# A change to a kernel

A Trainium2 kernel in raw Bass. Each change is traced through the code before it is run; then its result is given, and at the end why.

## The inputs

The reference program's inputs, by name, type and shape:

~~~text
x: float32 [3327, 128]
adj: float32 [3327, 3327]
L0_gnn_W: float32 [128, 128]
L0_gnn_b: float32 [128]
L1_gnn_cmt_weight: float32 [4096, 1]
L1_gnn_W: float32 [128, 128]
L1_gnn_a1: float32 [128, 1]
L1_gnn_a2: float32 [128, 1]
L2_gnn_node_weight: float32 [256, 128]
L2_gnn_node_bias: float32 [128]
L2_gnn_edge_weight: float32 [128, 128]
L2_gnn_edge_bias: float32 [128]
L3_gnn_gat_W: float32 [3, 128, 128]
L3_gnn_gat_a: float32 [3, 256, 1]
L3_gnn_edge_Wih: float32 [384, 128]
L3_gnn_edge_Whh: float32 [384, 128]
L3_gnn_edge_bih: float32 [384]
L3_gnn_edge_bhh: float32 [384]
L3_gnn_node_Wih: float32 [384, 128]
L3_gnn_node_Whh: float32 [384, 128]
L3_gnn_node_bih: float32 [384]
L3_gnn_node_bhh: float32 [384]
~~~

## The kernel

This version passes the check below. Parts that the changes do not touch are left out, as marked.

~~~python
from contextlib import ExitStack
import concourse.bass as bass
from concourse import mybir
from concourse.alu_op_type import AluOpType as ALU
ACT = mybir.ActivationFunctionType
AX = mybir.AxisListType
F32, BF16, F16, I8, I32 = (mybir.dt.float32, mybir.dt.bfloat16, mybir.dt.float16, mybir.dt.int8, mybir.dt.int32)
N, F = 3327, 128
P = 128
TILES = -(-N // P)
NP = TILES * P
GROUPS = TILES // 2
PAIRS = GROUPS // 2
GW = 2 * P
CHUNKS = GROUPS
CW = 2 * GW
# ... lines 17 to 23 left out
BLOCKS = [(o, min(MAX_WIDTH, NP - o)) for o in range(0, NP, MAX_WIDTH)]
G3 = 3 * F
VR = 6 * HEADS
def program(nc, d, out):
    ctx = ExitStack()
    with ctx:
        def sb(name, shape, dt=F32):
            return ctx.enter_context(nc.sbuf_tensor(name, shape, dt))
        def sem(name):
            return ctx.enter_context(nc.semaphore(name))
        x = sb("x", [P, TILES, F])
        y = sb("y", [P, TILES, F])
        xT = sb("xT", [P, NP])
        es = sb("es", [P, TILES, F])
        ebc = sb("ebc", [P, NP])
        shared = sb("shared", [P, NP])
        x16 = shared[:].bitcast(F16).rearrange("p (t k f) -> p t k f", t=TILES, k=2)
# ... lines 41 to 47 stand in the diff
        mask = qt[:, :, 0:CW // 2].bitcast(F16)
        nmask = qt[:, :, CW // 2:CW].bitcast(F16)
        ub = sb("ub", [P, 2, GW])
        upb = work[:, 0:2 * GW].rearrange("p (a n) -> p a n", a=2)
        unb = work[:, 2 * GW:4 * GW].rearrange("p (a n) -> p a n", a=2)
        stage = sb("stage", [P, 2, GW])
        hstage = sb("hstage", [P, 2, GW])
        gstage = sb("gstage", [P, 2, 2, VR], BF16)
        nstage = sb("nstage", [P, 2, 2, VR], BF16)
        hb = sb("hb", [P, 2, F])
        ident = sb("ident", [P, P])
        identb = sb("identb", [P, P], BF16)
        nident = sb("nident", [P, P], I8)
        ones = sb("ones", [P, P])
        sel = sb("sel", [VR, 2 * HEADS, P])
        bd = es[:].bitcast(I8)[:, 0:TILES // 4 + 1].rearrange("p a f -> p (a f)")[:, 0:NP].rearrange("p (t c) -> p t c", c=P)
        wrep = sb("wrep", [P, P])
        W0 = sb("W0", [P, F])
        W1 = sb("W1", [P, F])
        W1T = sb("W1T", [P, F])
        a1 = sb("a1", [P, 2])
        w12 = sb("w12", [P, 2])
        W2 = sb("W2", [P, 3, F])
        gW = sb("gW", [P, HEADS, F])
        gWT = sb("gWT", [P, HEADS, F])
        wk = sb("wk", [P, F])
# ... lines 74 to 78 left out
        gb = sb("gb", [P, 2, 4, F])
        gs = sb("gs", [P, TILES, VR + VR // 2], BF16)
        b0 = sb("b0", [P, F])
        b2 = sb("b2", [P, F])
        stats = sb("stats", [P, TILES, 6])
        cols = sb("cols", [P, 16, TILES])
        rs, sd, D, dg, mn, nf1, zs, std, rstd, ndg, npos, fin, mean, var, diff, nneg = (cols[:, k, :] for k in range(16))
        m2 = sb("m2", [P, 2, 2])
        um = sb("um", [P, 2, 2])
        nm = sb("nm", [P, 2, 2])
        rz = sb("rz", [P, 2, 2])
        row = sb("row", [1, 4])
        flag = sb("flag", [1, 4], I32)
# ... lines 92 to 103 stand in the diff
            return ps[:, 4 + 2 * par:6 + 2 * par, :]
        xT_kept = nc.dram_tensor("xT_kept", [P, NP], F32, kind="Internal").ap()
        ncodes = nc.dram_tensor("ncodes", [GROUPS, P, 2, NP], I8, kind="Internal").ap()
        codes = nc.dram_tensor("codes", [GROUPS, P, 2, NP], I8, kind="Internal").ap()
        weights_in = sem("weights_in")
        consts = sem("consts")
        wprod = sem("wprod")
        wprod_out = sem("wprod_out")
        nat_in = [sem("nat_in0"), sem("nat_in1")]
        coded = sem("coded")
        code_out = [sem("code_out0"), sem("code_out1")]
        summed = sem("summed")
        diag_prod = sem("diag_prod")
        diag_done = sem("diag_done")
        diag_out = sem("diag_out")
        small = sem("small")
        flag_row = sem("flag_row")
        flag_ready = sem("flag_ready")
        ring_in = [sem(f"ring_in{c}") for c in range(CHUNKS)]
        ring_free = sem("ring_free")
# ... lines 124 to 129 stand in the diff
        mask_done = sem("mask_done")
        u_done = sem("u_done")
        u_out = sem("u_out")
        z_done = sem("z_done")
        z_out = sem("z_out")
        y_done = sem("y_done")
        st_done = sem("st_done")
# ... lines 137 to 172 left out
        sync_passed = sem("sync_passed")
# ... lines 174 to 227 left out
        def groups(eng, body):
            body(0, 0, 0)
            body(1, 1, 0)
            with eng.Fori(0, (GROUPS - 3) // 2) as i:
                body(i * 2 + 2, 0, i + 1)
                body(i * 2 + 3, 1, i + 1)
            body(GROUPS - 1, 0, GROUPS // 2)
        def is_(g, k):
            return isinstance(g, int) and g == k
        def either(eng, section):
            eng.wait_ge(flag_ready, 1)
# ... lines 239 to 243 left out
        def passed(eng, s):
            eng.sem_inc(s, 1)
        def ge(eng, s, value):
            if not isinstance(value, int) or value > 0:
                eng.wait_ge(s, value)
        @block.sync
        def _(sp):
            k = [(x[:], d["x"])]
            k += [(dst[:], d[name]) for dst, name in ((W0, "W0"), (W1, "W1"), (W1T, "W1T"), (a1, "a12"), (W2, "W2"),
                                                      (gW, "gW"), (gWT, "gWT"), (ga, "ga"), (gru, "gru"))]
            k += [(b0[:], d["b0"].to_broadcast([P, F])), (hb[:, 0], d["b2"][0:1].to_broadcast([P, F])),
                  (hb[:, 1], d["b2"][1:2].to_broadcast([P, F]))]
            for e in range(2):
                k += [(gb[:, e, 0:3].rearrange("p a f -> p (a f)"), d["gbi"][e:e + 1].to_broadcast([P, G3])),
                      (stage[:, e], d["gbh"][e:e + 1, 0:2 * F].to_broadcast([P, 2 * F])),
                      (gb[:, e, 3], d["gbh"][e:e + 1, 2 * F:].to_broadcast([P, F]))]
            assert 16 * len(k) == W_ALL
            for dst, src in k:
                sp.dma_start(dst, src).then_inc(weights_in, 16)
            def nat_load(g, par):
                sp.dma_start(Pb[:, par], d["adj"][g]).then_inc(nat_in[par], 16)
            def nat(g, par, n):
                if not is_(g, 0) and not is_(g, GROUPS - 1):
                    sp.wait_ge(diag_done, g)
                    passed(sp, sync_passed)
# ... lines 269 to 277 stand in the diff
            def ring_group(pas, g, free, before):
                for c in range(CHUNKS):
                    sp.wait_ge(free, before + c + 1)
                    if c == 0 or pas == 3:
                        passed(sp, sync_passed)
                    sp.dma_start(ring[:, c], d["adjT"][g, :, c]).then_inc(ring_in[c], 16)
            def ring_pass(pas):
                with sp.Fori(0, GROUPS) as g:
                    ring_group(pas, g, ring_free, (g + pas * GROUPS) * CHUNKS)
            def code_load(unit, g, par):
# ... lines 288 to 295 stand in the diff
            ring_pass(1)
            for par in range(2):
                sp.wait_ge(code_in[par], 16 * USES[par])
            with sp.Fori(0, GROUPS) as g:
                for tt in range(2):
                    sp.dma_start(codes[bass.ds(g, 1), :, tt, bass.ds(g * GW + tt * P, P)].rearrange("o p c -> (o p) c"),
                                 bd[:, bass.ds(g * 2 + tt, 1), :].rearrange("p o c -> p (o c)")).then_inc(diag_out, 16)
            ring_pass(2)
            sp.wait_ge(diag_out, 16 * TILES)
            sp.wait_ge(gru_done, GROUPS)
            sp.wait_ge(ring_free, CHUNKS * (3 * GROUPS + 1))
            sp.sem_inc(ring_free_v, CHUNKS)
            def heads(negative):
                if negative:
                    sp.sem_inc(ncode_out, 16)
                    with sp.Fori(0, GROUPS) as g:
                        sp.wait_ge(ncoded, g * 2 + 2)
                        passed(sp, sync_passed)
                        sp.dma_start(Pb[:, 0], d["adj"][bass.ds(g, 1)].rearrange("o p a n -> (o p) a n")).then_inc(ncode_in, 16)
                        sp.wait_ge(ncoded, g * 2 + 4)
                        passed(sp, sync_passed)
                        sp.dma_start(ncodes[bass.ds(g, 1)].rearrange("o p a n -> (o p) a n"), code[:, 0]).then_inc(ncode_out, 16)
# ... lines 318 to 320 left out
                with sp.Fori(0, HEADS) as k:
                    def head_group(g, par, n):
                        if is_(g, 0):
                            code_load(k + 1, 0, 0)
                        if not is_(g, GROUPS - 1):
                            code_load(k + 1, g + 1, 1 - par)
                        if negative:
                            for tt in range(2):
                                for b, (o_, w) in enumerate(BLOCKS):
# ... lines 330 to 332 left out
                                    elif is_(g, 0) and tt == 0:
                                        sp.wait_ge(s_done, (k + 1) * TILES)
                                    else:
                                        sp.wait_ge(nstep, (t - 1) * NSTEPS + 2 * (b + NB - 4) + 3)
                                    passed(sp, sync_passed)
                                    sp.dma_start(nblock[:, (b + tt * NB) % 4, 0:w],
                                                 ncodes[bass.ds(g, 1), :, tt, o_:o_ + w].rearrange("o p w -> (o p) w")
                                                 ).then_inc(nblock_in[(b + tt * NB) % 4], 16)
                        ring_group(3, g, ring_free_v, (k * GROUPS + g) * CHUNKS)
                    groups(sp, head_group)
                if negative:
                    sp.wait_ge(s_done, (HEADS + 1) * TILES)
                    sp.dma_start(xT[:], xT_kept).then_inc(spilled, 16)
                    sp.wait_ge(spilled, 32)
                sp.sem_inc(xT_back, 1)
            either(sp, heads)
            full = N // P
            sp.wait_ge(x_done, 4 * TILES)
# ... lines 351 to 354 left out
        def _(pool):
            g_ = nc.gpsimd
            g_.memset(ones[:], 1.0).then_inc(consts, 1)
            pool.wait_ge(consts, 1)
            g_.affine_select(out=ident[:], in_=ones[:], compare_op=ALU.is_equal, fill=0.0, base=0,
                             pattern=[[-1, P]], channel_multiplier=1).then_inc(consts, 1)
            for k in range(2 * HEADS):
                g_.affine_select(out=sel[:, k], in_=ones[0:VR], compare_op=ALU.is_ge, fill=0.0, base=-3 * k,
                                 pattern=[[0, P]], channel_multiplier=1).then_inc(consts, 1)
            pool.wait_ge(consts, 2 + 2 * HEADS)
            for k in range(2 * HEADS):
                g_.affine_select(out=sel[:, k], in_=sel[:, k], compare_op=ALU.is_ge, fill=0.0, base=3 * k + 2,
# ... lines 367 to 379 stand in the diff
                if not is_(g, 0):
                    pool.wait_ge(z_done, 2 + 3 * GROUPS + g - 1)
                g_.tensor_copy(hstage[:, par], xT[:, bass.ds(g * GW, GW)])
                g_.tensor_tensor(stage[:, par].rearrange("p (a f) -> p a f", a=2), x[:, bass.ds(g * 2, 2)],
                                 ndg[:, bass.ds(g * 2, 2), None].to_broadcast([P, 2, F]), ALU.mult)
                g_.tensor_tensor(gstage[:, par], gs[:, bass.ds(g * 2, 2), 0:VR],
                                 npos[:, bass.ds(g * 2, 2), None].to_broadcast([P, 2, VR]), ALU.mult)
                op = g_.tensor_tensor(nstage[:, par], gs[:, bass.ds(g * 2, 2), VR // 2:],
                                      nneg[:, bass.ds(g * 2, 2), None].to_broadcast([P, 2, VR]), ALU.mult)
                op.then_inc(staged, 1)
            groups(pool, stage_l3)
            pool.wait_ge(diag_out, 16 * TILES)
            g_.memset(es[:], 0.0).then_inc(es_zero, 1)
            with pool.Fori(0, HEADS) as k:
                pool.wait_ge(z_done, 2 + (k + 4) * GROUPS)
                g_.tensor_copy(wk[:], gW[:, bass.ds(k, 1)].rearrange("p o f -> p (o f)"))
                g_.tensor_copy(selk[:, 1], sel[:, bass.ds(k + HEADS, 1)].rearrange("p o f -> p (o f)"))
                g_.tensor_copy(selk[:, 0], sel[:, bass.ds(k, 1)].rearrange("p o f -> p (o f)")).then_inc(wk_in, 1)
            pool.wait_ge(z_out, 2 + 7 * GROUPS)
            pool.wait_ge(xT_back, 1)
            def stage_gru(g, par, n):
                if not is_(g, 0):
                    pool.wait_ge(u_done, 7 * GROUPS + g - 1)
                g_.tensor_copy(stage[:, par].rearrange("p (a f) -> p a f", a=2),
                               es[:, bass.ds(g * 2, 2)]).then_inc(staged, 1)
                if not is_(g, 0):
                    pool.wait_ge(z_done, 2 + 7 * GROUPS + g - 1)
                g_.tensor_copy(hstage[:, par], xT[:, bass.ds(g * GW, GW)]).then_inc(hstaged, 1)
            groups(pool, stage_gru)
# ... lines 409 to 418 stand in the diff
            def turn_copies(first):
                for b, (o_, w) in enumerate(BLOCKS):
                    act.wait_ge(turned, first + b + 1)
                    A_(xT[:, o_:o_ + w], ps[:, b % 4, 0:w], ACT.Copy).then_inc(xT_done, 1)
            def score_copies(before):
                for b, (o_, w) in enumerate(BLOCKS):
                    act.wait_ge(e_done, before + b + 1)
                    A_(ebc[:, o_:o_ + w], ps[:, 4 + b % 2, 0:w], ACT.Copy, scale=1 / CODE).then_inc(e_out, 1)
            def sums(g, par, n):
# ... lines 428 to 440 stand in the diff
            act.wait_ge(small, F1_READY)
            def copy_chunk1(g, par, c):
                act.wait_ge(t_done, g * CHUNKS + c + 1)
                ge(act, mm_done, four_places.earlier(0, g, par, c))
                A_(four_places.sbuf(par, c), four_places.psum(par, c), ACT.Copy).then_inc(q_done_s, 1)
            def shift(g, par, tt):
                t = g * 2 + tt
                act.wait_ge(s_done, t + 1)
                f = nf1[:, bass.ds(t, 1)]
                A_(um[:, par, tt:tt + 1], m2[:, par, tt:tt + 1], ACT.Identity, bias=f)
                A_(Pb[:, par, tt], Pb[:, par, tt], ACT.Identity, bias=f).then_inc(shifted, 1)
            def prob(g, par, tt):
                t = g * 2 + tt
                act.wait_ge(leaky, t + 1)
                A_(Pb[:, par, tt], Pb[:, par, tt], ACT.Exp, bias=nm[:, par, tt:tt + 1], scale=-1.0,
                   accum_out=zs[:, bass.ds(t, 1)]).then_inc(p_done, 1)
            def probs(g, par, n):
                if is_(g, 0):
# ... lines 459 to 465 left out
                if not is_(g, 1):
                    copy_u(1, g - 2, par).then_inc(u_out, 1)
# ... lines 468 to 473 left out
            groups(act, probs)
            copy_u(1, GROUPS - 2, 1).then_inc(u_out, 1)
            for c in SCALAR_COPIES:
                copy_chunk1(GROUPS - 1, 0, c)
            copy_u(1, GROUPS - 1, 0).then_inc(u_out, 1)
            roots(1)
            def copies2(g, par, n):
                copy_u(2, g, par)
                A_(upb[:, par], UP(par), ACT.Copy).then_inc(u_out, 1)
# ... lines 483 to 485 left out
            def gru_tanh(e, g, w):
                act.wait_ge(pre_done, e * GROUPS + g + 1)
                A_(w.pre, w.pre, ACT.Tanh, scale=0.5).then_inc(th_done, 1)
            def gru_cand(e, g, w):
                act.wait_ge(cand_done, e * GROUPS + g + 1)
                A_(w.n, w.cand, ACT.Tanh).then_inc(n_done, 1)
            def copies3(g, par, n):
# ... lines 493 to 495 left out
                copy_u(3, g, par)
                A_(V[:, bass.ds(g * GW, GW)], UP(par)[0:VR], ACT.Copy).then_inc(u_out, 1)
            groups(act, copies3)
            gru_tanh(0, GROUPS - 1, one_space)
            gru_cand(0, GROUPS - 1, one_space)
            with act.Fori(0, HEADS) as k:
                act.wait_ge(s_done, (k + 1) * TILES)
                score_copies((k + 1) * NB)
                def head_probs(g, par, n):
                    for tt in range(2):
                        act.wait_ge(s_done, (k + 1) * TILES + g * 2 + tt + 1)
                        A_(Pb[:, par, tt], Pb[:, par, tt], ACT.Exp, bias=m2[:, par, tt:tt + 1], scale=-1.0,
                           accum_out=zs[:, bass.ds(g * 2 + tt, 1)]).then_inc(p_done, 1)
                    if not is_(g, 0):
                        copy_u(k + 4, g - 1, 1 - par).then_inc(u_out, 1)
                groups(act, head_probs)
                copy_u(k + 4, GROUPS - 1, 0).then_inc(u_out, 1)
            def copies4(g, par, n):
                copy_u(7, g, par, scale=1.0 / HEADS).then_inc(u_out, 1)
                if not (is_(g, 0) or is_(g, 1)):
                    gru_cand(1, g - 2, two_spaces[par])
                if not is_(g, 0):
                    gru_tanh(1, g - 1, two_spaces[1 - par])
            groups(act, copies4)
            gru_cand(1, GROUPS - 2, two_spaces[1])
            gru_tanh(1, GROUPS - 1, two_spaces[0])
            gru_cand(1, GROUPS - 1, two_spaces[0])
            roots(3)
        @block.tensor
        def _(pe):
            mm = nc.tensor.matmul
            pe.sem_inc(z_done, 2)
            pe.wait_ge(weights_in, W_ALL)
            mm(ps[:, 7, 0:2], lhsT=W1T[:], rhs=a1[:], start=True, stop=True)
# ... lines 530 to 538 stand in the diff
                for tt in range(2):
                    for k, (u, w) in enumerate(mats(par)):
                        last = mm(Z(par)[:, tt], lhsT=u[:, tt * P:(tt + 1) * P], rhs=w, start=(k == 0),
                                  stop=(k == len(mats(par)) - 1))
                last.then_inc(z_done, 1)
            def u_finished(count):
                pe.wait_ge(ring_free, (count + 1) * CHUNKS)
                pe.sem_inc(u_done, 1)
            def turn(first, before):
                for b, (o_, w) in enumerate(BLOCKS):
                    pe.wait_ge(x_done, first + (o_ + w) // P)
                    if b >= 4:
                        pe.wait_ge(xT_done, before + b - 3)
                    for q in range(w // P):
                        last = nc.tensor.transpose(ps[:, b % 4, q * P:(q + 1) * P], x[:, o_ // P + q], ident[:])
                    last.then_inc(turned, 1)
            def scores(weight, src, before, ready=None):
                for b, (o_, w) in enumerate(BLOCKS):
                    if ready is not None:
                        pe.wait_ge(xT_done, ready + b + 1)
# ... lines 559 to 582 stand in the diff
                    k = (base + g) * CHUNKS + c
                    if c == 0:
                        pe.wait_ge(p_done, (base + g) * 2 + 2)
                    wait_bank(pe, unit, g, par, c, places)
                    for jj in range(2):
                        for tt in range(2):
                            last = nc.tensor.transpose(places.psum(par, c)[:, (2 * jj + tt) * P:(2 * jj + tt + 1) * P],
                                                       Pb[:, par, tt, (2 * c + jj) * P:(2 * c + jj + 1) * P], ident[:])
                    last.then_inc(t_done, 1)
                def use_chunk(g, par, c):
                    wait_copied(pe, unit, g, c)
                    for jj in range(2):
                        last = mm(UA(par), lhsT=x[:, 2 * c + jj], rhs=places.sbuf(par, c)[:, jj * GW:(jj + 1) * GW],
                                  start=(c == 0 and jj == 0), stop=(c == CHUNKS - 1 and jj == 1))
                    last.then_inc(mm_done, 1)
                    if c == CHUNKS - 1:
                        pe.wait_ge(mm_done, (base + g + 1) * CHUNKS)
                        pe.sem_inc(u_done, 1)
                def body(g, par, n):
                    for c in range(CHUNKS):
# ... lines 603 to 605 left out
                        elif not is_(g, 0):
                            use_chunk(g - 1, 1 - par, CHUNKS - places.lag + c)
                        if c == 5 and not is_(g, 0):
                            product(seq, g - 1, 1 - par, lambda q: [(ub[:, q], w)])
                groups(pe, body)
                for c in range(CHUNKS - places.lag, CHUNKS):
                    use_chunk(GROUPS - 1, 0, c)
                product(seq, GROUPS - 1, 0, lambda q: [(ub[:, q], w)])
            turn(0, 0)
            pe.wait_ge(small, WREP_READY)
            scores(wrep[:], xT, 0, ready=0)
            for t in range(TILES):
                last = mm(ps[:, 6, t:t + 1], lhsT=xT[:, t * P:(t + 1) * P], rhs=w12[:, 0:1], start=True, stop=True)
            last.then_inc(cols_done, 1)
            attention(1, 0, W1[:], four_places)
            pe.wait_ge(x_done, 2 * TILES)
            pe.wait_ge(small, X16_READY)
            def layer2(negative):
# ... lines 624 to 629 left out
                def dense2(g, par, n):
                    for c in range(CHUNKS):
                        pe.wait_ge(ring_in[c], (g + 1 + GROUPS) * 16)
                        pe.wait_ge(mask_done, g * CHUNKS + c + 1)
                        for jj in range(2):
                            cut = slice(jj * GW, (jj + 1) * GW)
                            first, final = (c == 0 and jj == 0), (c == CHUNKS - 1 and jj == 1)
                            for to, m in ((UP(par), mask), (UN(par), nmask))[:1 + negative]:
                                for k in range(2):
                                    mm(to, lhsT=x16[:, 2 * c + jj, k], rhs=m[:, (c + par) % 2, cut],
                                       start=first and k == 0, stop=final and k == 1)
                            last = mm(UA(par), lhsT=x[:, 2 * c + jj], rhs=ring[:, c, cut], start=first, stop=final)
                        last.then_inc(ring_free, 1)
                        if c == 1 and not is_(g, 0):
                            product2(g - 1, 1 - par)
                    u_finished(GROUPS + g + 1)
                groups(pe, dense2)
                product2(GROUPS - 1, 0)
            either(pe, layer2)
            turn(2 * TILES, NB)
            for t in range(TILES):
                if t % 4 == 0:
                    pe.wait_ge(xT_done, NB + t // 4 + 1)
                last = mm(ps[:, 6, 6 * t:6 * t + 6], lhsT=xT[:, t * P:(t + 1) * P],
                          rhs=v6[:].rearrange("p a k -> p (a k)"), start=True, stop=True)
            last.then_inc(cols_done, 1)
            pe.wait_ge(small, GS_READY)
            def gate_products(seq, e, g, par):
                pe.wait_ge(u_out, seq * GROUPS + g + 1)
                pe.wait_ge(z_out, seq * GROUPS + g + (2 if is_(g, 0) else 1))
                for tt in range(2):
                    cut = slice(tt * P, (tt + 1) * P)
                    gt = GT(par)[:, tt]
                    mm(gt[:, G3:4 * F], lhsT=hstage[:, par, cut], rhs=gru[:, 2 * e + 1, 2 * F:], start=True, stop=True)
                    mm(gt[:, 2 * F:G3], lhsT=ub[:, par, cut], rhs=gru[:, 2 * e, 2 * F:], start=True, stop=True)
                    mm(gt[:, 0:2 * F], lhsT=ub[:, par, cut], rhs=gru[:, 2 * e, 0:2 * F], start=True, stop=False)
                    last = mm(gt[:, 0:2 * F], lhsT=hstage[:, par, cut], rhs=gru[:, 2 * e + 1, 0:2 * F], start=False,
                              stop=True)
                last.then_inc(z_done, 1)
            def layer3(negative):
                masked = ((mask, 0, gstage), (nmask, VR // 2, nstage))[:1 + negative]
# ... lines 671 to 677 stand in the diff
                                    mm(UP(par)[0:VR, cut], lhsT=diagonal[:, par, tt], rhs=identb[:], start=False, stop=False)
                                mm(UA(par)[:, cut], lhsT=stage[:, par, cut], rhs=ident[:], start=False, stop=False)
                        pe.wait_ge(ring_in[c], (g + 1 + 2 * GROUPS) * 16)
                        pe.wait_ge(mask_done, (GROUPS + g) * CHUNKS + c + 1)
                        for jj in range(2):
                            cut = slice(jj * GW, (jj + 1) * GW)
                            first, final = (c == 0 and jj == 0), (c == CHUNKS - 1 and jj == 1)
                            for m, at, _ in masked:
                                mm(UP(par)[0:VR], lhsT=gs[:, 2 * c + jj, at:at + VR], rhs=m[:, (c + par) % 2, cut],
                                   start=first and at == 0, stop=final and m is masked[-1][0])
                            last = mm(UA(par), lhsT=x[:, 2 * c + jj], rhs=ring[:, c, cut], start=first, stop=final)
                        last.then_inc(ring_free, 1)
                        if c == 1 and not is_(g, 0):
                            gate_products(3, 0, g - 1, 1 - par)
                    u_finished(2 * GROUPS + g + 1)
                groups(pe, dense3)
# ... lines 694 to 696 left out
            def heads(negative):
                with pe.Fori(0, HEADS) as k:
                    pe.wait_ge(wk_in, k + 1)
                    scores(selk[:, 0], V, (k + 1) * NB)
                    if negative:
                        pe.wait_ge(e_out, (k + 2) * NB)
                        for b, (o_, w) in enumerate(BLOCKS):
                            if b >= 2:
                                pe.wait_ge(em_out, k * NB + b - 1)
                            mm(ps[:, 4 + b % 2, 0:w], lhsT=selk[:, 1], rhs=V[:, o_:o_ + w], start=True,
                               stop=True).then_inc(em_done, 1)
# ... lines 708 to 714 stand in the diff
                last.then_inc(u_done, 1)
                if not is_(g, 0):
                    pe.wait_ge(hstaged, g)
                    gate_products(7, 1, g - 1, 1 - par)
            pe.wait_ge(z_out, 2 + 7 * GROUPS)
            groups(pe, node)
            pe.wait_ge(hstaged, GROUPS)
            gate_products(7, 1, GROUPS - 1, 0)
        @block.vector
        def _(ve):
            v = nc.vector
            steps = [0]
            def step(ins):
                ins.then_inc(small, 1)
                steps[0] += 1
                ve.wait_ge(small, steps[0])
            ve.sem_inc(z_out, 2)
            step(v.memset(epsc[:], EPS))
            ve.wait_ge(weights_in, W_ALL)
            ve.wait_ge(consts, CONSTS)
            step(v.tensor_tensor(b2[:], hb[:, 0], hb[:, 1], ALU.add))
            step(v.tensor_tensor(gb[:, :, 0:2].rearrange("p e a f -> p e (a f)"),
                                 gb[:, :, 0:2].rearrange("p e a f -> p e (a f)"), stage[:], ALU.add))
            ve.wait_ge(wprod, 1)
            step(v.tensor_copy(w12[:], ps[:, 7, 0:2]))
# ... lines 740 to 749 stand in the diff
                    op = v.tensor_tensor(hb[:, tt], Pb[:, par, tt, bass.ds(g * GW + tt * P, P)], ident[:], ALU.mult)
                op.then_inc(diag_prod, 1)
                ve.wait_ge(coded, g + 1)
                for tt in range(2):
                    v.tensor_tensor(bd[:, bass.ds(g * 2 + tt, 1)].rearrange("p o c -> p (o c)"),
                                    code[:, par, tt, bass.ds(g * GW + tt * P, P)], nident[:], ALU.min)
                ve.wait_ge(diag_prod, g + 1)
                v.tensor_reduce(dg[:, bass.ds(g * 2, 2)], hb[:], AX.X, ALU.add).then_inc(diag_done, 1)
            groups(ve, scan)
            ve.wait_ge(diag_done, GROUPS)
            step(v.tensor_reduce(fin[:, 0:1], mn[:, :], AX.X, ALU.min))
            check(steps[0], MIN_READY)
            step(v.tensor_scalar(ndg[:, :], dg[:, :], -1.0, None, ALU.mult))
# ... lines 763 to 781 stand in the diff
                for tt in range(2):
                    op = v.bn_stats(tile(stats, g * 2 + tt), tile(y, g * 2 + tt))
                op.then_inc(st_done, 1)
            def residual(seq, layer, g):
                ve.wait_ge(z_out, 2 + seq * GROUPS + g + 1)
                v.tensor_tensor(y[:, bass.ds(g * 2, 2)], hb[:], x[:, bass.ds(g * 2, 2)], ALU.add).then_inc(y_done, 1)
                statistics(layer, g)
            def norm(layer):
                ve.wait_ge(st_done, (layer + 1) * GROUPS)
                a, b = stats[:, :, 1], stats[:, :, 4]
                v.tensor_tensor(mean[:, :], a, b, ALU.add)
                v.tensor_tensor(var[:, :], stats[:, :, 2], stats[:, :, 5], ALU.add)
                step(v.tensor_tensor(diff[:, :], a, b, ALU.subtract))
# ... lines 795 to 801 stand in the diff
                                    ALU.mult).then_inc(x_done, 1)
            def finish0(g, par, n):
                ve.wait_ge(z_done, 2 + g + 1)
                for tt in range(2):
                    op = v.scalar_tensor_tensor(hb[:, tt], Z(par)[:, tt], column(D, g * 2 + tt), b0[:], ALU.mult, ALU.add)
                op.then_inc(z_out, 1)
                ve.wait_ge(z_out, 2 + g + 1)
                v.scalar_tensor_tensor(y[:, bass.ds(g * 2, 2)], hb[:], 0.0, x[:, bass.ds(g * 2, 2)], ALU.max,
                                       ALU.add).then_inc(y_done, 1)
                statistics(0, g)
            groups(ve, finish0)
            norm(0)
            def attention(unit, times_A, finish, negative=False):
                base = unit * GROUPS
                places = two_places if negative else four_places
                own = range(CHUNKS) if times_A else VECTOR_COPIES
                def negative_scores(g, par, tt):
                    t = ((unit - 1) * GROUPS + g) * 2 + tt
                    for b, (o_, w) in enumerate(BLOCKS):
# ... lines 821 to 824 left out
                        tmp = stage[:].rearrange("p a n -> p (a n)")[:, 0:w]
                        v.scalar_tensor_tensor(tmp, nblock[:, q, 0:w], -CODE, xT[:, o_:o_ + w], ALU.mult,
                                               ALU.subtract).then_inc(nstep, 1)
                        ve.wait_ge(nstep, t * NSTEPS + 2 * b + 2)
                        v.tensor_tensor(Pb[:, par, tt, o_:o_ + w], Pb[:, par, tt, o_:o_ + w], tmp, ALU.min).then_inc(nstep, 1)
                        ve.wait_ge(nstep, t * NSTEPS + 2 * b + 3)
                    v.tensor_reduce(m2[:, par, tt:tt + 1], Pb[:, par, tt], AX.X, ALU.min).then_inc(s_done, 1)
                def score(g, par, n, tt):
# ... lines 833 to 835 left out
                    if is_(g, 0) and tt == 0 and times_A:
                        ve.wait_ge(e_leaky, unit * NB)
                    passed(ve, vector_passed)
                    v.tensor_tensor_reduce(Pb[:, par, tt], code[:, par, tt], ebc[:], -CODE, 3e38, ALU.add, ALU.min,
                                           m2[:, par, tt:tt + 1]).then_inc(nstep if negative else s_done, 1)
                    if negative:
                        ve.wait_ge(nstep, ((unit - 1) * TILES + g * 2 + tt) * NSTEPS + 1)
# ... lines 843 to 850 left out
                def copy_chunk(g, par, c):
# ... lines 852 to 854 left out
                    dst, src = places.sbuf(par, c), places.psum(par, c)
                    if times_A:
                        ve.wait_ge(ring_in[c], ((unit - 1) * GROUPS + g + 1 + 3 * GROUPS) * 16)
# ... lines 858 to 861 left out
                    if times_A:
                        wait_copied(ve, unit, g, c)
                        ve.sem_inc(ring_free_v, 1)
# ... lines 865 to 893 left out
            def finish1(g, par):
                ve.wait_ge(z_done, 2 + GROUPS + g + 1)
                ge(ve, rz_done, g)
                v.reciprocal(rz[:, par], zs[:, bass.ds(g * 2, 2)]).then_inc(rz_done, 1)
# ... lines 898 to 904 left out
            ve.wait_ge(x_done, 2 * TILES)
# ... lines 906 to 908 left out
            def masks(pas, g, par, c, negative):
                k = (pas * GROUPS + g) * CHUNKS + c
                ve.wait_ge(ring_in[c], (g + 1 + pas * GROUPS) * 16)
                ve.wait_ge(ring_free, k + CHUNKS - 1)
                if negative:
                    v.tensor_scalar(nmask[:, (c + par) % 2], ring[:, c], 0.0, None, ALU.is_lt)
                v.tensor_scalar(mask[:, (c + par) % 2], ring[:, c], 0.0, None, ALU.is_gt).then_inc(mask_done, 1)
# ... lines 916 to 921 left out
            def layer2(negative):
                def copy_un(g, par):
                    if negative:
                        ve.wait_ge(u_done, 2 * GROUPS + g + 1)
# ... lines 926 to 949 left out
            def gru_a(seq, e, g, par, w, before):
                ve.wait_ge(z_done, 2 + seq * GROUPS + g + 1)
                ge(ve, gru_done, before)
                bias = gb[:, e].rearrange("p a f -> p (a f)")
# ... lines 954 to 956 left out
                v.tensor_tensor(w.pre, gt[:, :, 0:2 * F], b_(0, 2 * F), ALU.add).then_inc(pre_done, 1)
                v.tensor_tensor(w.hn, gt[:, :, G3:4 * F], b_(G3, 4 * F), ALU.add)
                v.tensor_tensor(w.inn, gt[:, :, 2 * F:G3], b_(2 * F, G3), ALU.add).then_inc(z_out, 1)
            def gru_b(seq, e, g, w):
                k = e * GROUPS + g
                ve.wait_ge(th_done, k + 1)
                ve.wait_ge(z_out, 2 + seq * GROUPS + g + 1)
                v.scalar_tensor_tensor(w.rh, w.pre[:, :, 0:F], 1.0, w.hn, ALU.add, ALU.mult).then_inc(gv, 1)
                ve.wait_ge(gv, k * 4 + 1)
                v.scalar_tensor_tensor(w.cand, w.rh, 0.5, w.inn, ALU.mult, ALU.add).then_inc(cand_done, 1)
            def gru_c(e, g, w, base):
                k = e * GROUPS + g
                ve.wait_ge(n_done, k + 1)
                v.tensor_tensor(w.hm, x[:, bass.ds(g * 2, 2)], w.n, ALU.subtract).then_inc(gv, 1)
                ve.wait_ge(gv, k * 4 + 2)
                v.scalar_tensor_tensor(w.rh, w.pre[:, :, F:2 * F], 1.0, w.hm, ALU.add, ALU.mult).then_inc(gv, 1)
                ve.wait_ge(gv, k * 4 + 3)
                v.scalar_tensor_tensor(w.hn, w.rh, 0.5, w.n, ALU.mult, ALU.add).then_inc(gv, 1)
# ... lines 975 to 996 left out
            def heads(negative):
                if negative:
                    ve.sem_inc(ncoded, 2)
                    with ve.Fori(0, GROUPS) as g:
                        ve.wait_ge(ncode_in, (g + 1) * 16)
                        ve.wait_ge(ncode_out, g * 16 + 16)
                        v.tensor_scalar(code[:, 0], Pb[:, 0], 0.0, NO_EDGE, ALU.is_ge, ALU.mult).then_inc(ncoded, 1)
# ... lines 1004 to 1009 left out
                with ve.Fori(0, HEADS) as k:
# ... lines 1011 to 1014 left out
                    if negative:
                        for b, (o_, w) in enumerate(BLOCKS):
                            ve.wait_ge(em_done, k * NB + b + 1)
                            v.tensor_copy(xT[:, o_:o_ + w], ps[:, 4 + b % 2, 0:w]).then_inc(em_out, 1)
# ... lines 1019 to 1023 left out
                    def finish_head(g, par):
                        ve.wait_ge(z_done, 2 + (k + 4) * GROUPS + g + 1)
                        ve.wait_ge(rz_done, (k + 1) * GROUPS + g)
                        v.reciprocal(rz[:, par], zs[:, bass.ds(g * 2, 2)]).then_inc(rz_done, 1)
                        ve.wait_ge(rz_done, (k + 1) * GROUPS + g + 1)
                        for tt in range(2):
                            op = v.scalar_tensor_tensor(tile(es, g * 2 + tt), Z(par)[:, tt], rz[:, par, tt:tt + 1],
                                                        tile(es, g * 2 + tt), ALU.mult, ALU.add)
# ... lines 1032 to 1034 left out
            def node_stats(g):
                ve.wait_ge(gru_done, GROUPS + g + 1)
                passed(ve, vector_passed)
# ... lines 1038 to 1040 left out
            def body4(g, par, n):
                early = is_(g, 0) or is_(g, 1)
                if not early:
                    gru_c(1, g - 2, two_spaces[par], y)
                if not is_(g, 0):
# ... lines 1046 to 1049 left out
            groups(ve, body4)
            gru_c(1, GROUPS - 2, two_spaces[1], y)
            gru_b(7, 1, GROUPS - 1, two_spaces[0])
            node_stats(GROUPS - 2)
            gru_c(1, GROUPS - 1, two_spaces[0], y)
            node_stats(GROUPS - 1)
            norm(3)
def check(got, want):
# ... lines 1058 to 1066 stand in the diff
    from concourse.bass_utils import run_bass_kernel_spmd
    def get(name):
        return np.asarray(inputs[name])
    pad = NP - N
    adj = np.pad(get("adj"), ((0, pad), (0, pad)))
    xin = np.pad(get("x"), ((0, pad), (0, 0)))
    heads = get("L3_gnn_gat_W")
    arrays = {
        "adj": adj.reshape(GROUPS, 2, P, NP).transpose(0, 2, 1, 3),
        "adjT": adj.T.reshape(CHUNKS, 2, P, GROUPS, GW).transpose(3, 2, 0, 1, 4).reshape(GROUPS, P, CHUNKS, CW),
        "x": xin.reshape(TILES, P, F).transpose(1, 0, 2),
        "W0": get("L0_gnn_W"),
        "b0": get("L0_gnn_b")[None],
# ... lines 1080 to 1082 left out
        "W2": np.stack([get("L2_gnn_edge_weight"), get("L2_gnn_node_weight")[:F], get("L2_gnn_node_weight")[F:]], axis=1),
# ... lines 1084 to 1086 left out
        "ga": get("L3_gnn_gat_a").reshape(HEADS, 2, F).transpose(2, 0, 1),
# ... lines 1088 to 1095 left out
    out = nc.dram_tensor("out", (N, F), F32, kind="ExternalOutput").ap()
    program(nc, d, out)
    return run_bass_kernel_spmd(nc, [arrays], core_ids=[0]).results[0]["out"]
~~~

## The check

Each version is built for the chip and then run in the instruction-level simulator with its race detector on. The run must end, and the outputs must be finite and agree with the reference within bounds. A version can fail by a data race, a semaphore race, a deadlock, NaN or inf, wrong values, a read of memory that it has not written, or a refusal by the build. The simulator fills memory that was never written with NaN and refuses most reads of bytes that still belong to an earlier tile.

## Change 1, to the kernel above

~~~diff
--- before.py
+++ after.py
@@ -41,7 +41,6 @@
         V = shared[0:VR, :]
         ring = sb("ring", [P, CHUNKS, CW])
         Pb = sb("Pb", [P, 2, 2, NP])
-        xs = Pb[:, 0, 0, :].rearrange("p (t f) -> p t f", f=F)
         code = sb("code", [P, 2, 2, NP], I8)
         work = code[:].rearrange("p a b n -> p (a b n)").bitcast(F32)
         qt = sb("qt", [P, 2, CW])
@@ -92,12 +91,14 @@
         ps = ctx.enter_context(nc.psum_tensor("ps", [P, 8, MAX_WIDTH], F32))
         def UA(par):
             return ps[:, par, 0:GW]
+        def U0(g):
+            return ps[:].rearrange("p b n -> p (b n)")[:, bass.ds(g * GW, GW)]
         def UP(par):
             return ps[:, 2 + par, 0:GW]
         def UN(par):
             return ps[:, 4 + par, 0:GW]
         def Z(par):
-            return ps[:, 6 + par, 0:GW].rearrange("p (a f) -> p a f", a=2)
+            return ps[:, 7, par * GW:(par + 1) * GW].rearrange("p (a f) -> p a f", a=2)
         def TB(k):
             return ps[:, 2 + k, :]
         def GT(par):
@@ -124,6 +125,8 @@
         ring_free_v = sem("ring_free_v")
         code_in = [sem("code_in0"), sem("code_in1")]
         root = sem("root")
+        sd_done = sem("sd_done")
+        D_done = sem("D_done")
         xs_done = sem("xs_done")
         staged = sem("staged")
         hstaged = sem("hstaged")
@@ -269,9 +272,14 @@
                     sp.wait_ge(summed, g * 2)
                     passed(sp, sync_passed)
                     nat_load(g + 1, 1 - par)
+                for q in range(GROUPS):
+                    sp.wait_ge(ring_free, g * GROUPS + q + 1)
+                    passed(sp, sync_passed)
+                    sp.dma_start(ring[:, q], d["adjT"][q, :, g]).then_inc(ring_in[q], 16)
                 sp.wait_ge(coded, g + 1)
                 passed(sp, sync_passed)
                 sp.dma_start(codes[g], code[:, par]).then_inc(code_out[par], 16)
+            sp.sem_inc(ring_free, CHUNKS)
             nat_load(0, 0)
             nat_load(1, 1)
             groups(sp, nat)
@@ -288,8 +296,6 @@
                 ge(sp, s_done, (unit * GROUPS + g) * 2 if is_(g, 0) else (unit * GROUPS + g - 1) * 2)
                 passed(sp, sync_passed)
                 sp.dma_start(code[:, par], codes[g]).then_inc(code_in[par], 16)
-            sp.sem_inc(ring_free, CHUNKS)
-            ring_pass(0)
             for par in range(2):
                 sp.wait_ge(code_out[par], 16 * USES[par])
             groups(sp, lambda g, par, n: code_load(0, g, par))
@@ -367,13 +373,6 @@
                                  pattern=[[0, P]], channel_multiplier=-1).then_inc(consts, 1)
             g_.tensor_copy(identb[:], ident[:]).then_inc(consts, 1)
             g_.tensor_scalar(nident[:], ident[:], NO_EDGE, 0.0, ALU.mult, ALU.add).then_inc(consts, 1)
-            pool.wait_ge(xs_done, TILES)
-            def stage_x(g, par, n):
-                if not is_(g, 0):
-                    ge(pool, u_done, g - 1)
-                g_.tensor_copy(stage[:, par].rearrange("p (a f) -> p a f", a=2),
-                               xs[:, bass.ds(g * 2, 2)]).then_inc(staged, 1)
-            groups(pool, stage_x)
             pool.wait_ge(xT_done, 2 * NB)
             pool.wait_ge(small, GS_READY)
             def stage_l3(g, par, n):
@@ -409,10 +408,10 @@
         @block.scalar
         def _(act):
             A_ = nc.scalar.activation
-            def copy_u(seq, g, par, scale=1.0):
+            def copy_u(seq, g, par, scale=1.0, src=None):
                 act.wait_ge(u_done, seq * GROUPS + g + 1)
                 act.wait_ge(z_done, seq * GROUPS + g + (2 if is_(g, 0) else 1))
-                return A_(ub[:, par], UA(par), ACT.Copy, scale=scale)
+                return A_(ub[:, par], UA(par) if src is None else src, ACT.Copy, scale=scale)
             def roots(layer):
                 act.wait_ge(mv_done, layer + 1)
                 A_(std[:, :], var[:, :], ACT.Sqrt, bias=epsc[:], scale=1 / F).then_inc(root, 1)
@@ -428,13 +427,12 @@
                 act.wait_ge(nat_in[par], (n + 1) * 16)
                 for tt in range(2):
                     ge(act, summed, g * 2 + tt)
-                    A_(ps[:].rearrange("p a b -> p (a b)")[:, 0:NP], Pb[:, par, tt], ACT.Copy,
-                       accum_out=rs[:, bass.ds(g * 2 + tt, 1)]).then_inc(summed, 1)
+                    A_(ebc[:], Pb[:, par, tt], ACT.Copy, accum_out=rs[:, bass.ds(g * 2 + tt, 1)]).then_inc(summed, 1)
+                act.wait_ge(summed, g * 2 + 2)
+                A_(sd[:, bass.ds(g * 2, 2)], rs[:, bass.ds(g * 2, 2)], ACT.Sqrt, bias=ones[:, 0:1]).then_inc(sd_done, 1)
+            act.wait_ge(consts, 1)
             groups(act, sums)
-            act.wait_ge(summed, TILES)
-            act.wait_ge(consts, 1)
-            A_(sd[:, :], rs[:, :], ACT.Sqrt, bias=ones[:, 0:1]).then_inc(root, 1)
-            groups(act, lambda g, par, n: copy_u(0, g, par).then_inc(u_out, 1))
+            groups(act, lambda g, par, n: copy_u(0, g, par, src=U0(g)).then_inc(u_out, 1))
             roots(0)
             turn_copies(0)
             score_copies(0)
@@ -530,9 +528,7 @@
             for k in range(HEADS):
                 last = mm(ps[:, 7, 2 + 2 * k:4 + 2 * k], lhsT=gWT[:, k], rhs=ga[:, k], start=True, stop=True)
             last.then_inc(wprod, 1)
-            pe.wait_ge(small, MIN_READY)
             pe.wait_ge(consts, CONSTS)
-            mm(ps[0:1, 7, 128:256], lhsT=fin[:, 0:1], rhs=ident[:], start=True, stop=True).then_inc(flag_row, 1)
             def product(seq, g, par, mats):
                 pe.wait_ge(u_out, seq * GROUPS + g + 1)
                 pe.wait_ge(z_out, seq * GROUPS + g + (2 if is_(g, 0) else 1))
@@ -559,24 +555,28 @@
                     ge(pe, e_out, before + b - 1)
                     mm(ps[:, 4 + b % 2, 0:w], lhsT=weight, rhs=src[:, o_:o_ + w], start=True,
                        stop=True).then_inc(e_done, 1)
-            pe.wait_ge(xs_done, TILES)
             def dense0(g, par, n):
-                for c in range(CHUNKS):
-                    if c == CHUNKS - 1:
-                        pe.wait_ge(staged, g + 1)
+                pe.wait_ge(xs_done, g + 1)
+                for q in range(0, GROUPS, 2):
+                    wide = min(2, GROUPS - q)
+                    if q == GROUPS - 1:
                         for tt in range(2):
-                            mm(UA(par)[:, tt * P:(tt + 1) * P], lhsT=stage[:, par, tt * P:(tt + 1) * P], rhs=ident[:],
+                            mm(U0(g)[:, tt * P:(tt + 1) * P], lhsT=stage[:, par, tt * P:(tt + 1) * P], rhs=ident[:],
                                start=False, stop=False)
-                    pe.wait_ge(ring_in[c], (g + 1) * 16)
+                    for k in range(wide):
+                        pe.wait_ge(ring_in[q + k], (g + 1) * 16)
                     for jj in range(2):
-                        last = mm(UA(par), lhsT=xs[:, 2 * c + jj], rhs=ring[:, c, jj * GW:(jj + 1) * GW],
-                                  start=(c == 0 and jj == 0), stop=(c == CHUNKS - 1 and jj == 1))
-                    last.then_inc(ring_free, 1)
-                    if c == 1 and not is_(g, 0):
-                        product(0, g - 1, 1 - par, lambda q: [(ub[:, q], W0[:])])
-                u_finished(g + 1)
+                        last = mm(ps[:, q // 2, 0:wide * GW].rearrange("p (a n) -> p a n", a=wide),
+                                  lhsT=stage[:, par, jj * P:(jj + 1) * P], rhs=ring[:, q:q + wide, jj * GW:(jj + 1) * GW],
+                                  start=(is_(g, 0) and jj == 0), stop=(is_(g, GROUPS - 1) and jj == 1))
+                    last.then_inc(ring_free, wide)
             groups(pe, dense0)
-            product(0, GROUPS - 1, 0, lambda q: [(ub[:, q], W0[:])])
+            pe.wait_ge(ring_free, (GROUPS + 1) * CHUNKS)
+            pe.sem_inc(u_done, GROUPS)
+            pe.wait_ge(small, MIN_READY)
+            mm(ps[0:1, 7, 2 * P:3 * P], lhsT=fin[:, 0:1], rhs=ident[:], start=True, stop=True).then_inc(flag_row, 1)
+            pe.wait_ge(flag_ready, 1)
+            groups(pe, lambda g, par, n: product(0, g, par, lambda q: [(ub[:, q], W0[:])]))
             def attention(seq, unit, w, places):
                 base = unit * GROUPS
                 def turn_chunk(g, par, c):
@@ -671,7 +671,7 @@
                 def dense3(g, par, n):
                     for c in range(CHUNKS):
                         if c == CHUNKS - 1:
-                            pe.wait_ge(staged, GROUPS + g + 1)
+                            pe.wait_ge(staged, g + 1)
                             for tt in range(2):
                                 cut = slice(tt * P, (tt + 1) * P)
                                 for _, _, diagonal in masked:
@@ -708,7 +708,7 @@
                     attention(k + 4, k + 1, wk[:], two_places if negative else four_places)
             either(pe, heads)
             def node(g, par, n):
-                pe.wait_ge(staged, 2 * GROUPS + g + 1)
+                pe.wait_ge(staged, GROUPS + g + 1)
                 for tt in range(2):
                     cut = slice(tt * P, (tt + 1) * P)
                     last = nc.tensor.transpose(UA(par)[:, cut], stage[:, par, cut], ident[:])
@@ -740,10 +740,25 @@
             step(v.tensor_scalar(wrep[:], ones[:], w12[:, 1:2], None, ALU.mult))
             check(steps[0], WREP_READY)
             step(v.tensor_copy(v6[:], ps[:, 7, 2:2 + 2 * HEADS].rearrange("p (k a) -> p a k", a=2)))
+            def tile(a, t):
+                return a[:, bass.ds(t, 1)].rearrange("p o f -> p (o f)")
+            def column(a, t):
+                return a[:, bass.ds(t, 1)]
+            def column2(a, g):
+                return a[:, bass.ds(g * 2, 2)]
             def scan(g, par, n):
                 ve.wait_ge(nat_in[par], (n + 1) * 16)
                 ge(ve, diag_done, g)
                 v.tensor_reduce(mn[:, bass.ds(g * 2, 2)], Pb[:, par], AX.X, ALU.min)
+                ve.wait_ge(sd_done, g + 1)
+                v.reciprocal(column2(D, g), column2(sd, g)).then_inc(D_done, 1)
+                ve.wait_ge(D_done, g + 1)
+                if not (is_(g, 0) or is_(g, 1)):
+                    ve.wait_ge(ring_free, g * GROUPS)
+                for tt in range(2):
+                    op = v.tensor_scalar(stage[:, par, tt * P:(tt + 1) * P], tile(x, g * 2 + tt), column(D, g * 2 + tt),
+                                         None, ALU.mult)
+                op.then_inc(xs_done, 1)
                 ge(ve, code_out[par], n * 16)
                 v.tensor_scalar(code[:, par], Pb[:, par], 0.0, NO_EDGE, ALU.is_le, ALU.mult).then_inc(coded, 1)
                 for tt in range(2):
@@ -763,19 +778,8 @@
             step(v.tensor_scalar(npos[:, :], dg[:, :], 0.0, -1.0, ALU.is_gt, ALU.mult))
             step(v.tensor_scalar(nneg[:, :], dg[:, :], 0.0, -1.0, ALU.is_lt, ALU.mult))
             ve.wait_ge(flag_row, 1)
-            step(v.tensor_reduce(row[0:1, 0:1], ps[0:1, 7, 128:256], AX.X, ALU.min))
+            step(v.tensor_reduce(row[0:1, 0:1], ps[0:1, 7, 2 * P:3 * P], AX.X, ALU.min))
             v.tensor_scalar(flag[0:1, 0:1], row[0:1, 0:1], 0.0, None, ALU.is_lt).then_inc(flag_ready, 1)
-            ve.wait_ge(root, 1)
-            step(v.reciprocal(D[:, :], sd[:, :]))
-            ve.wait_ge(summed, TILES)
-            with ve.Fori(0, TILES) as t:
-                v.tensor_scalar(xs[:, bass.ds(t, 1)].rearrange("p o f -> p (o f)"),
-                                x[:, bass.ds(t, 1)].rearrange("p o f -> p (o f)"), D[:, bass.ds(t, 1)], None,
-                                ALU.mult).then_inc(xs_done, 1)
-            def tile(a, t):
-                return a[:, bass.ds(t, 1)].rearrange("p o f -> p (o f)")
-            def column(a, t):
-                return a[:, bass.ds(t, 1)]
             def statistics(layer, g):
                 ve.wait_ge(y_done, layer * GROUPS + g + 1)
                 passed(ve, vector_passed)
@@ -795,7 +799,7 @@
                 v.tensor_scalar(mean[:, :], mean[:, :], 0.5, None, ALU.mult)
                 step(v.scalar_tensor_tensor(diff[:, :], diff[:, :], F / 4, diff[:, :], ALU.mult, ALU.mult))
                 v.tensor_tensor(var[:, :], var[:, :], diff[:, :], ALU.add).then_inc(mv_done, 1)
-                ve.wait_ge(root, layer + 2)
+                ve.wait_ge(root, layer + 1)
                 step(v.reciprocal(rstd[:, :], std[:, :]))
                 for t in range(TILES):
                     v.tensor_scalar(tile(x, t), tile(y, t), column(mean, t), column(rstd, t), ALU.subtract,
@@ -1058,9 +1062,9 @@
     assert got == want, (got, want)
 WREP_READY = 5
 MIN_READY = 7
-F1_READY = 16
-X16_READY = 22
-GS_READY = 31
+F1_READY = 15
+X16_READY = 21
+GS_READY = 30
 def kernel(**inputs):
     import numpy as np
     from concourse import bacc
~~~

### Trace

1. Hunks in order.
- `xs` (view of `Pb[:, 0, 0]`) removed.
- `U0(g)` added: flat PSUM columns g*256..g*256+255. `Z(par)` moves from bank 6+par to bank 7, columns par*256..par*256+255.
- Semaphores `sd_done`, `D_done` added.
- SP `nat`: 13 ring loads `adjT[q, :, g]` per group; `sem_inc(ring_free, 13)` moved up; `ring_pass(0)` removed.
- Pool `stage_x` removed.
- ACT: `copy_u` takes `src`; `sums` writes `ebc` and takes the square root per group; `consts` wait moved.
- PE: the MIN_READY wait and flag matmul move after `dense0`; `dense0` runs source by source; `staged` offsets drop by GROUPS.
- DVE: `tile`/`column` moved; `scan` computes D and scaled x into `stage`; flag read moves to columns 256:384; `root` wait lowered.
- Three step constants drop by 1.

2. Sizes: TILES=26, NP=3328, GROUPS=CHUNKS=13, GW=256, CW=512. U0(12) ends at column 3328 = 6.5 banks of 512. So U0 fills banks 0-5 and half of 6, and bank 7 is free of it. No U0 slice crosses a bank.

3. Is the new product the same sum? `ring[:, q]` = `adjT[q, :, g]` has rows of source tiles 2g, 2g+1 and the columns of group q. With lhsT `stage[:, par, jj*P:...]` (tile 2g+jj) the output is [F, 256] for group q, placed at bank q//2. q=0,2,..,10 take 512 columns; q=12 takes 256. Start is only at g=0, jj=0, the first write in each bank. The identity matmul for g=0 comes at q=12, after bank 0 was started; for g=12 it adds to bank 6 before that bank's stop. Values agree.

4. Ring semaphores. SP gives 13. At g=0 loads wait 1..13, met. At g=1, q=0 waits 14; PE's first pair gives 15, which covers q=0 and q=1 together. At g=1, q=12 waits 26, met by the increment of 1 at q=12. At g=12, q=12 waits 169 = 13+12*13. After dense0 the count is 182 = (GROUPS+1)*CHUNKS, the value PE waits for. Each `ring_in[q]` reaches 13*16, so the pass-1 waits still fit. `then_inc(ring_free, wide)` adds 2 on a matmul; the Trainium skill speaks of compute increments of 1 and gives no refusal for 2, so a small build risk stays.

5. `stage` reuse. `scan` g=2 waits `ring_free` >= 26: 13 plus the 13 of dense0(0), the last reader of slot 0. At g=12 it waits 156 = 13+11*13, dense0(10) done. For g=0 and 1 the earlier contents (biases) were read in a `step` that was waited. PE reads after `xs_done` g+1. Nothing overlaps here.

6. D chain: ACT waits `summed` g*2+2 before reading `rs`, increments `sd_done`; DVE waits g+1, then `D_done` g+1 before using D. `ones` is written before `consts` reaches 1, and Pool itself waits for that value before its next increment. `ebc` rewrites are separated by `ge(act, summed, g*2 + tt)`; score copies come after. All initialised.

7. Deadlock? nat(g) on SP waits for dense0(g-1), which needs `xs_done` g from scan(g-1) and ring loads made in nat(g-1). scan(g) needs nat_in (loaded in nat(g-1), or up front), `sd_done`, dense0(g-2), and code_out of g-2. nat(g) then waits `coded` g+1 from scan(g), which does not need nat(g) itself. For g=12 no load follows. The chain advances. PE no longer waits MIN_READY before dense0, and scan needs no flag. No cycle.

8. Removed waits and counters. Pool's 13 `staged` increments vanish, and dense3 waits g+1, node GROUPS+g+1: consistent. `root` loses one increment and norm waits layer+1. Steps: fin is 7, ndg 8, npos 9, nneg 10, row 11, and the D step is gone, hence one fewer in each later constant.

9. Flag row: PE writes bank 7, columns 256:384, after `small` 7 (w12 and v6 reads of bank 7 were steps 4 and 6). DVE reads it after `flag_row`; PE waits `flag_ready` 1 before any product. This use of bank 7 is ordered.

10. Copies: `u_done` jumps by 13 after all ring_free. ACT reads U0(g) from banks 0-6 while PE writes only bank 7. Separate banks.

11. Is the new `Z` safe in one bank? product(g) waits `u_out` g+1 and `z_out` g+1 (2 for g=0). `z_out` starts at 2. product(1) needs `z_out` >= 2, true with no finish0 done. Its `u_out` 2 comes from copy_u(1), which waits `z_done` >= 2, also the initial value. So product(1) may follow product(0) at once. Meanwhile finish0(0) waits `z_done` 3, then reads `Z(par)[:, tt]` = bank 7, columns 0:256, on all partitions. PE writes `Z(1)` = bank 7, columns 256:512. Nothing orders the two.

12. Middle trip, g=6: product(6) needs `z_out` 7, i.e. five finishes (0..4). finish0(5) needs only `z_done` 8 and may be reading bank 7 as product(6) writes it. At g=12, product(12) needs `z_out` 13, finishes 0..10; finish0(11) is unordered with it. The bytes are disjoint, but the Trainium skill's PSUM page says a TensorE write and a VectorE read in the same bank and quadrant collide even at disjoint columns, and must be guarded by bank. Before the change Z(0) and Z(1) were banks 6 and 7, so the same two-deep waits sufficed.

13. Is the overlap likely in time? For the first two products the copies run ahead, so PE's next matmul pair starts when the previous one ends, the moment DVE begins its read. In attention, `finish1`'s read of Z and the next product also use bank 7 for both parities. Printed waits there are partly left out, but finish0 already decides.

14. Weighing. Arithmetic, ring counts, stage reuse and progress all close. The remaining faults are the increment of 2 (minor doubt) and the unguarded sharing of bank 7, present from the first two products. If only exact bytes were compared, the version would likely pass; on a bank basis it should be reported as a PSUM conflict between PE product(g+1) and DVE finish0(g). The forecast is a data race.

Verdict before the run: it fails with a data race (chance of passing: 30 in 100).

### Result

The version failed with a data race.

~~~text
RaceCondition: Single-core race (core 0)
WRITE(code) without proper synchronization with prior op READ(code) which is DVE instruction #134, but this WRITE is only synchronized with DVE instructions through #131. The current op is SDMA packets on HWDGE queue of SP (qSPDynamicHW) engines 0,1,2,3,4,5,6,7,8,9,10,11,12,13,14,15 (#214 on engine 0).
Prior Instruction I-9278 : DVE TensorTensor wait:S[coded]>=13 out=[dt.int8@es_set+3072:[[13312, 128], [1, 128]]] in=[dt.int8@code_set+3072:[[13312, 128], [1, 128]], dt.int8@nident_set:[[128, 128], [1, 128]]] op=AluOpType.min 
Current Instruction I-491 :  SP DMACopy out=[dt.int8@code_set:[[13312, 128], [1, 6656]]] in=[dt.int8@codes_set:[[6656, 128], [1, 6656]]] queue=qSPDynamicHW mode=Copy oob_is_err=True cce_op=AluOpType.bypass single_packet=False ant_dge_precooked=True  update:S[code_in0]+=16
~~~

## Trying a fix

The message sets SP's load of `code[:, 0]` from `codes[0]` against DVE's `min` into `bd`. Offset 3072 is 12*GW, so the read is scan(12), tt=0. The load is ordered through DVE #131: SP's `code_out` waits follow the store, which follows `coded` 13. Two `hb` products and the `min`, #134, come after that increment. For g=0 and g=1 of unit 0, `s_done` has target 0, so `ge` waits for nothing. The deleted `ring_pass(0)` had covered this: it waited for PE, whose `xs_done` came after every scan. A repair must order unit 0's loads after the `min` reads. `diag_done` 13, raised by scan(12)'s last instruction, covers both slots; placed before the load loop, it delays no natural-order load.

~~~diff
--- before.py
+++ after.py
@@ -299,4 +299,5 @@
             for par in range(2):
                 sp.wait_ge(code_out[par], 16 * USES[par])
+            sp.wait_ge(diag_done, GROUPS)
             groups(sp, lambda g, par, n: code_load(0, g, par))
             ring_pass(1)
~~~

Count 13 is the final value of `diag_done`, so no increment is left to race with the wait. By then SP has issued every load and store scan(12) needs, so no deadlock should arise. Both `min` reads of each slot precede the counted increment. The main risk is a later fault hidden so far: the two halves of `Z` share bank 7 without a wait between PE and DVE. Their bytes are disjoint, so a byte-based race check would accept them. Chance of passing: 77 in 100.

The patched version failed with a data race.

~~~text
PsumBankConflict: PSUM bank conflict (core 0): DVE READ(ps) and the earlier PE WRITE(ps) both use PSUM bank 7, partitions 0-31, and nothing orders them: the earlier instruction is PE instruction #217 and engine DVE is only synchronized with PE instructions through #215. Two engines may not access one 2048-byte PSUM bank within the same 32-partition quadrant at the same time, reads included and whether or not their bytes overlap (here partitions 0-127 on PE and 0-127 on DVE): the bank is one single-ported RAM per partition and the hardware does not arbitrate. On trn2 the NEFF runs to completion and NRT reports TRAINIUM_NC_ERROR_TYPE_PSUM_COLLISION (NRT_EXEC_COMPLETED_WITH_ERR, code 1004), a colliding read can return corrupted data and a colliding Activation or DVE write is mostly dropped; measured for every pairing of a PE write, an Activation read or write and a DVE read or write in one block, clean across quadrants and across banks. Order the two with a semaphore wait, or put them on different banks. (neuron-cc's scheduler fences such pairs, in a pass concourse does not run; Tile se
~~~

### A second try, on top of the first

The first fault no longer shows; one it hid does, as trace steps 11 and 12 foresaw. PE matmuls count four weight products, 13*16 in `dense0` and the flag row, 213. Thus product(0) is #214 and #215, product(1) #216 and #217. finish0(0) waits `z_done` 3, #215, while product(1) needs only the initial `z_out` 2. The changed `Z` puts both parities in bank 7. The message is cut after the rule. Later products share `Z`, so parities need separate banks again: 6 and 7, columns GW to 2*GW, since U0(12) holds bank 6's first half. Then copy_u(12) must not read bank 6 beside finish0(10): `z_out` 13 counts finishes 0 to 10. Serialising products instead would rest on left-out attention code.

~~~diff
--- before.py
+++ after.py
@@ -99,5 +99,5 @@
             return ps[:, 4 + par, 0:GW]
         def Z(par):
-            return ps[:, 7, par * GW:(par + 1) * GW].rearrange("p (a f) -> p a f", a=2)
+            return ps[:, 6 + par, GW:2 * GW].rearrange("p (a f) -> p a f", a=2)
         def TB(k):
             return ps[:, 2 + k, :]
@@ -434,5 +434,9 @@
             act.wait_ge(consts, 1)
             groups(act, sums)
-            groups(act, lambda g, par, n: copy_u(0, g, par, src=U0(g)).then_inc(u_out, 1))
+            def copies0(g, par, n):
+                if is_(g, GROUPS - 1):
+                    act.wait_ge(z_out, GROUPS)
+                copy_u(0, g, par, src=U0(g)).then_inc(u_out, 1)
+            groups(act, copies0)
             roots(0)
             turn_copies(0)
~~~

Banks 6 and 7 are those `Z` had in the passing kernel, so the old two-deep waits fit. Starting a product in bank 6 clears written bits, not U0(12)'s data. copy_u(12) already follows product(10) through `z_done` 13; product(12) follows the copy. finish0(10) needs no later copy, so the new wait cannot close a cycle. The flag's columns are read before `flag_ready`. Remaining risks are a stricter view of bank 6's cleared bits and faults in later layers. Chance of passing: 83 in 100.

The patched version passed the check.

The passing run, not made on a chip, confirms that the `diag_done` wait and the separate `Z` banks together cure both faults. No run tested the `z_out` wait alone. By the bank rule it is needed, since U0(12) and `Z(0)` share bank 6; it gives up the overlap of copy_u(12) with finish0(10). The count of four weight products takes HEADS as 3, which rests on a left-out line.

## Why change 1 failed

A DMA overwrite of bytes that another engine's compute instructions read needs a wait that covers the last reader, a rule borne out by the first message and the code; the Trainium skill's strict FIFO VectorE queue lets one later increment cover both reads. Engines are unsynchronised on the chip too, so wrong diagonal codes are possible, though the intervening DMA makes the window unlikely to be hit (not run). For `Z`, PSUM is guarded by bank and quadrant; one bank per parity, together with the two-deep waits, had protected it.

The trace in hindsight. The verdict of a data race held, but the first race reported was not the one predicted: steps 11 and 12 found a real second fault, which the second run reported once the first was gone. Step 8, on removed waits, never asked what `ring_pass(0)` had ordered. False: step 14, "If only exact bytes were compared, the version would likely pass"; the `min` read and the `code_in0` DMA touch the same bytes. Step 14's list of remaining faults is incomplete for the same reason. The doubt over an increment of 2 is settled for the checker: the patched version keeps `wide` and passed.

To carry over. When waits are removed or moved, as with the DMA pass here, list what they ordered by way of other engines, and check that each later overwrite that relied on them still follows every reader, not only the DMA that copied the buffer out.
